# Order of the ScalarE work inside the per-tile attention loop: softmax exponentials of the next tile against evacuation of the turned weights

A Trainium2 kernel in raw Bass, reviewed for correctness before it was run.

## The reference

~~~python
import numpy as np
import jax
import jax.numpy as jnp
def _softmax(x, axis=-1):
    return jax.nn.softmax(x, axis=axis)
def _gelu(x):
    return jax.nn.gelu(x, approximate=True)
def _silu(x):
    return jax.nn.silu(x)
def _sigmoid(x):
    return jax.nn.sigmoid(x)
def _layernorm(x, axis=-1, eps=1e-05):
    m = jnp.mean(x, axis=axis, keepdims=True)
    v = jnp.var(x, axis=axis, keepdims=True)
    return (x - m) / jnp.sqrt(v + eps)
def _scatter_add(tgt, idx, src, axis=0):
    return tgt.at[idx].add(src)
def _segment_sum(src, seg, n):
    return jax.ops.segment_sum(src, seg, n)
kernel_name = 'mk_xattn_seq_d1_seqx_r2_51e4e8'
def setup_inputs(seed: int=0):
    np.random.seed(seed)
    _w = jnp.asarray
    def _rec_inputs():
        import jax
        import jax.numpy as jnp
        _rk = jax.random.key(seed)
        x = -0.0001548 + 1 * jax.random.normal(jax.random.fold_in(_rk, 1), (4, 2048, 640), jnp.float32)
        _lenS = 2048 - jax.random.randint(jax.random.fold_in(_rk, 7), (4,), 0, max(1, 2048 // 4) + 1, jnp.int32)
        _lenS2 = 154 - jax.random.randint(jax.random.fold_in(_rk, 8), (4,), 0, max(1, 154 // 4) + 1, jnp.int32)
        _ctx_768P = jax.random.normal(jax.random.fold_in(_rk, 11), (4, 16, 384), jnp.float32)
        _ctx_768c = jax.random.dirichlet(jax.random.fold_in(_rk, 511), 0.3 * jnp.ones((16,), jnp.float32), (4, 154))
        _ctx_768t = jnp.einsum('bsk,bkd->bsd', _ctx_768c, _ctx_768P)
        _ctx_768t = _ctx_768t * jax.lax.rsqrt(jnp.mean(jnp.square(_ctx_768t)) + 1e-12) * 0.953939
        ctx_768 = 0.00141353 + 0.998943 * (_ctx_768t + 0.3 * jax.random.normal(jax.random.fold_in(_rk, 611), (4, 154, 384), jnp.float32))
        return (x, ctx_768)
    x, ctx_768 = _rec_inputs()
    def _L0_xattn_setup():
        import jax, jax.numpy as jnp
        import numpy as np
        HEADS = 8
        NUM_TOKENS = 4
        CROSS_ATTENTION_DIM = 384
        def _mha(q, k, v, heads=HEADS):
            B, Sq, H = q.shape
            Sk = k.shape[1]
            d = H // heads
            qh = q.reshape(B, Sq, heads, d).transpose(0, 2, 1, 3)
            kh = k.reshape(B, Sk, heads, d).transpose(0, 2, 1, 3)
            vh = v.reshape(B, Sk, heads, d).transpose(0, 2, 1, 3)
            scores = jnp.einsum('bhqd,bhkd->bhqk', qh, kh) * jnp.asarray(d, q.dtype) ** (-0.5)
            probs = jax.nn.softmax(scores, axis=-1)
            out = jnp.einsum('bhqk,bhkd->bhqd', probs, vh)
            return out.transpose(0, 2, 1, 3).reshape(B, Sq, H)
        key = jax.random.key(seed)
        ks = jax.random.split(key, 10)
        B, S, H, CAD, T = (4, 512, 640, CROSS_ATTENTION_DIM, NUM_TOKENS)
        sc = 0.02
        return {'hidden_states': jax.random.normal(ks[0], (B, S, H), jnp.float32), 'encoder_hidden_states': jax.random.normal(ks[1], (B, 77 + T, CAD), jnp.float32), 'Wq': jax.random.normal(ks[2], (H, H), jnp.float32) * sc, 'Wk': jax.random.normal(ks[3], (CAD, H), jnp.float32) * sc, 'Wv': jax.random.normal(ks[4], (CAD, H), jnp.float32) * sc, 'Wq_ca': jax.random.normal(ks[5], (T, H), jnp.float32) * sc, 'Wk_ca': jax.random.normal(ks[6], (CAD, H), jnp.float32) * sc, 'Wv_ca': jax.random.normal(ks[7], (CAD, H), jnp.float32) * sc, 'Wout': jax.random.normal(ks[8], (H, H), jnp.float32) * sc, 'b_out': jnp.zeros((H,), jnp.float32)}
    _L0_xattn_all = _L0_xattn_setup()
    _L0_xattn_in = {k: v for k, v in _L0_xattn_all.items() if k in ('Wq', 'Wk', 'Wv', 'Wq_ca', 'Wk_ca', 'Wv_ca', 'Wout', 'b_out')}
    del _L0_xattn_all
    return {'x': x, 'ctx_768': ctx_768, 'L0_xattn_Wq': _L0_xattn_in['Wq'], 'L0_xattn_Wk': _L0_xattn_in['Wk'], 'L0_xattn_Wv': _L0_xattn_in['Wv'], 'L0_xattn_Wq_ca': _L0_xattn_in['Wq_ca'], 'L0_xattn_Wk_ca': _L0_xattn_in['Wk_ca'], 'L0_xattn_Wv_ca': _L0_xattn_in['Wv_ca'], 'L0_xattn_Wout': _L0_xattn_in['Wout'], 'L0_xattn_b_out': _L0_xattn_in['b_out']}
def reference(x, ctx_768, L0_xattn_Wq, L0_xattn_Wk, L0_xattn_Wv, L0_xattn_Wq_ca, L0_xattn_Wk_ca, L0_xattn_Wv_ca, L0_xattn_Wout, L0_xattn_b_out):
    import jax
    import jax.numpy as jnp
    def _L0_xattn_ref(hidden_states, encoder_hidden_states, Wq, Wk, Wv, Wq_ca, Wk_ca, Wv_ca, Wout, b_out):
        import jax, jax.numpy as jnp
        import numpy as np
        HEADS = 8
        NUM_TOKENS = 4
        CROSS_ATTENTION_DIM = 384
        def _mha(q, k, v, heads=HEADS):
            B, Sq, H = q.shape
            Sk = k.shape[1]
            d = H // heads
            qh = q.reshape(B, Sq, heads, d).transpose(0, 2, 1, 3)
            kh = k.reshape(B, Sk, heads, d).transpose(0, 2, 1, 3)
            vh = v.reshape(B, Sk, heads, d).transpose(0, 2, 1, 3)
            scores = jnp.einsum('bhqd,bhkd->bhqk', qh, kh) * jnp.asarray(d, q.dtype) ** (-0.5)
            probs = jax.nn.softmax(scores, axis=-1)
            out = jnp.einsum('bhqk,bhkd->bhqd', probs, vh)
            return out.transpose(0, 2, 1, 3).reshape(B, Sq, H)
        residual = hidden_states
        unet_size = residual.shape[1]
        end_pos = encoder_hidden_states.shape[1] - NUM_TOKENS
        enc = encoder_hidden_states[:, :end_pos, :]
        ca = encoder_hidden_states[:, end_pos:, :]
        query = hidden_states @ Wq
        keyt = enc @ Wk
        valt = enc @ Wv
        hs = _mha(query, keyt, valt)
        ca_q1 = jnp.einsum('btc,th->bch', ca, Wq_ca)
        indices = np.linspace(0, CROSS_ATTENTION_DIM - 1, unet_size).astype(np.int64)
        ca_q1 = ca_q1[:, indices, :]
        ca_hs1 = _mha(ca_q1, residual, residual)
        ca_q2 = ca_hs1 @ Wq
        ca_k2 = ca @ Wk_ca
        ca_v2 = ca @ Wv_ca
        ca_hs2 = _mha(ca_q2, ca_k2, ca_v2)
        out = hs + ca_hs2
        out = out @ Wout + b_out
        out = out + residual
        return out
    x = _L0_xattn_ref(x, ctx_768, L0_xattn_Wq, L0_xattn_Wk, L0_xattn_Wv, L0_xattn_Wq_ca, L0_xattn_Wk_ca, L0_xattn_Wv_ca, L0_xattn_Wout, L0_xattn_b_out)
    return x
_drawn_inputs = setup_inputs
def setup_inputs(seed=0):
    import zlib
    import numpy as np
    out = dict(_drawn_inputs(seed))
    spreads = {'L0_xattn_b_out': (0.0, 0.1)}
    factors = {'L0_xattn_Wq': 8.0, 'L0_xattn_Wk': 8.0, 'L0_xattn_Wq_ca': 8.0, 'L0_xattn_Wk_ca': 8.0}
    for name, (base, spread) in spreads.items():
        noise = np.random.default_rng([zlib.crc32(name.encode()), seed]).standard_normal(out[name].shape)
        drawn = base * np.exp(spread * noise) if base else spread * noise
        out[name] = jnp.asarray(drawn.astype(out[name].dtype))
    for name, factor in factors.items():
        out[name] = (out[name] * factor).astype(out[name].dtype)
    return out
~~~

## The kernel before

This version passed the check below.

Parts that the change does not touch are left out, as marked.

~~~python
from contextlib import ExitStack
import numpy as np
import concourse.bass as bass
from concourse import mybir
F32 = mybir.dt.float32
F32R = mybir.dt.float32r
ACT = mybir.ActivationFunctionType
ALU = mybir.AluOpType
AX_X = mybir.AxisListType.X
B, S, HID = 4, 2048, 640
HEADS, DH = 8, 80
CAD, TOK, CTX = 384, 4, 154
KEYS = CTX - TOK
SCALE = float(DH) ** -0.5
P = 128
KT = HID // P
CT = CAD // P
CHUNK = 512
CHUNKS = S // CHUNK
ST = CHUNK // P
NST = S // P
VW = DH + 1
REM = KEYS - P
GRP = 4
HT = HEADS * TOK
HALF = HID // 2
BH = B * HT
ROW_OF = np.linspace(0, CAD - 1, S).astype(np.int64)
WIN0 = [int(ROW_OF[CHUNK * i]) for i in range(CHUNKS)]
WIN = max(int(ROW_OF[CHUNK * i + CHUNK - 1]) - WIN0[i] + 1 for i in range(CHUNKS))
TILE_HEADS = [[h for h in range(HEADS) if h * DH < (j + 1) * P and (h + 1) * DH > j * P] for j in range(KT)]
PAIRS = [(j, h) for j in range(KT) for h in TILE_HEADS[j]]
PAIR_AT = {jh: n for n, jh in enumerate(PAIRS)}
BANK_HEADS = [[0, 1, 2], [3, 4, 5], [6, 7]]
# ... lines 35 to 42 left out
RUNS = score_runs()
SLOTS = S // P
def turns():
    order = [("x", 0, kt) for kt in range(KT)] + [("q", 0, j) for j in range(KT)] + [("gather", 0)]
    for s in range(SLOTS):
        c, t = divmod(s, ST)
        ahead = c + 1 < CHUNKS
# ... lines 50 to 64 left out
X_EARLY = [[], [0, 1], [2, 3], []]
X_LATE = [[], [], [4], []]
GATHER_AT = 1
T_USE, T_USED, T_COPIED = turns()
T_HIGH = {}
# ... lines 70 to 72 left out
T_HIGHS = len(T_HIGH)
START = 1
G_ORDER = [("x", 0, 0), ("x", 1, 1), ("x", 2, 0), ("x", 3, 1), ("x", 4, 0)]
G_USE, G_TOTAL = {}, [0, 0]
# ... lines 77 to 79 left out
def constants():
# ... lines 81 to 97 left out
    spread = np.tile(np.eye(TOK, dtype=np.float32), (1, 3 * HEADS))
# ... lines 99 to 109 left out
def cross_attention(nc, x, ctx, Wq, Wk, Wv, Wq_ca, Wk_ca, Wv_ca, Wout, b_out,
                    c_ident, c_head_of, c_block_of, c_pick, c_rem_of, c_last_row, c_hi_lo, c_spread, out):
    with ExitStack() as stack:
        def sb(name, shape, dt=F32):
            return stack.enter_context(nc.sbuf_tensor(name, shape, dt))
        def sem(name):
            return stack.enter_context(nc.semaphore(name))
# ... lines 117 to 128 left out
        vw2_all = nc.dram_tensor("vw2_all", (3 * HT + 2, B, HID), F32, kind="Internal").ap()
# ... lines 130 to 181 left out
        ps_t = stack.enter_context(nc.psum_tensor("ps_t", [P, 2, 512], F32))
        ps_s = stack.enter_context(nc.psum_tensor("ps_s", [P, 3, 512], F32))
        ps_w = stack.enter_context(nc.psum_tensor("ps_w", [P, 3, 512], F32))
# ... lines 185 to 217 left out
        SETUP_LOADS = 17
        KV_LOADS = 5
# ... lines 220 to 231 left out
        def _(sp):
# ... lines 233 to 251 left out
            with sp.Fori(0, B) as b:
# ... lines 253 to 287 left out
                for c in range(CHUNKS):
# ... lines 289 to 291 left out
                    if 1 <= c < CHUNKS - 1:
                        sp.wait_ge(y_ready, START + b * SLOTS + c * ST)
                        load_x(c + 1, (c + 1) % 2)
        @block.tensor
        def _(pe):
# ... lines 297 to 349 left out
            with pe.Fori(0, B) as b:
# ... lines 351 to 452 left out
                pe.wait_ge(v_rem_in, 16 * GRP * (b + 1))
                tile0, chunk0 = b * SLOTS, b * CHUNKS
                def turn_for_q(c, kts):
                    if 0 in kts:
                        pe.wait_ge(xc_in[c % 2], 16 * (b * CHUNKS + 2 + c // 2 + 1))
                    for kt in kts:
                        use = ("x", c, kt)
                        pe.wait_ge(t_free[bank_of(use)], before(b, use))
                        turn_x(c % 2, kt, bank_of(use), t_full)
                def queries(c):
                    if c:
                        pe.wait_ge(ot_low, tile0 + c * ST - 1)
                    for j in range(KT):
                        use = ("q", c, j)
                        if j == 0:
                            pe.wait_ge(t_free[bank_of(use)], before(b, use))
                            pe.wait_ge(t_free[1 - bank_of(use)], before(b, ("q", c, 1)))
                        elif j > 1:
                            pe.wait_ge(t_free[bank_of(use)], before(b, use))
                        cols = slice(j * P, (j + 1) * P)
                        for kt in range(KT):
                            last = mm3(ps_t[:, bank_of(use), :], wq_h[:, kt, cols], wq_l[:, kt, cols], xt_h[:, kt, :],
                                       xt_l[:, kt, :], kt == 0, kt == KT - 1)
                        last.then_inc(t_full[bank_of(use)], 1)
                def gather(c):
                    use = ("gather", c)
                    pe.wait_ge(pick_in, 16 * (chunk0 + c + 1))
                    pe.wait_ge(p2c_ready, chunk0 + c + 1)
                    pe.wait_ge(t_free[bank_of(use)], before(b, use))
                    mm(ps_t[0:3 * HT, bank_of(use), :], p2_chunk[:, :], pick[:, :], True, True).then_inc(t_full[bank_of(use)], 1)
                def tile_scores(s):
                    c, t = divmod(s, ST)
                    if s:
                        pe.wait_ge(p_ready, tile0 + s)
                    seen = None
                    for bank, j, h0, hs in RUNS:
                        if t == 0:
                            pe.wait_ge(t_free[bank_of(("q", c, j))], copied(b, ("q", c, j)))
                        c0 = (h0 - BANK_HEADS[bank][0]) * KEYS
                        at = PAIR_AT[(j, h0)]
                        rows = slice(t * P, (t + 1) * P)
                        last = mm3(ps_s[:, bank, c0:c0 + hs * KEYS], qt_h[:, j, rows], qt_l[:, j, rows],
                                   keys_h[:, at:at + hs, :].rearrange("p h k -> p (h k)"),
                                   keys_l[:, at:at + hs, :].rearrange("p h k -> p (h k)"), bank != seen, True)
                        seen = bank
                    last.then_inc(s_full, 1)
                def turn_weights(s, parts):
                    if parts[0] == 0:
                        if s:
                            pe.wait_ge(ot_low, tile0 + s)
                        pe.wait_ge(p_ready, tile0 + s + 1)
                    else:
                        pe.wait_ge(rem_ready, tile0 + s + 1)
                    for part in parts:
                        use = ("p", s, part)
                        bank = bank_of(use)
                        pe.wait_ge(t_free[bank], before(b, use))
                        if part < 2:
                            for q in range(GRP):
                                last = turned(ps_t[:, bank, q * P:(q + 1) * P], probs[:, GRP * part + q, 0:P])
                        else:
                            for r in range(2):
                                last = turned(ps_t[0:GRP * REM, bank, r * P:(r + 1) * P],
                                              probs_rem[:, GRP * r:GRP * (r + 1), :].rearrange("p q k -> p (q k)"))
                        last.then_inc(t_full[bank], 1)
                def values(s):
                    banks = (2, 0)
                    for r in range(2):
                        use = ("p", s, r)
                        pe.wait_ge(t_free[bank_of(use)], copied(b, use))
                        if r == 1:
                            pe.wait_ge(ya_ready, START + tile0 + s)
                        for q in range(GRP):
                            h = GRP * r + q
                            mm(ps_w[:, banks[r], q * VW:(q + 1) * VW], probs_t[:, h, :], v_main[:, h, :], q == 0, False)
                    use = ("p", s, 2)
                    pe.wait_ge(t_free[bank_of(use)], copied(b, use))
                    for r in range(2):
                        mm(ps_w[:, banks[r], 0:GRP * VW], probs_t[0:GRP * REM, HEADS + r, :],
                           v_rem[:, r, :, :].rearrange("p q v -> p (q v)"), False, True).then_inc(ov_full, 1)
                def turn_o(s):
                    pe.wait_ge(on_ready, tile0 + s + 1)
                    for bank in range(2):
                        pe.wait_ge(t_free[bank], before(b, ("o", s, bank)))
                    for j in range(KT):
                        last = turned(ps_t_flat[:, j * P:(j + 1) * P], o_norm[:, j * P:(j + 1) * P])
                        if j in (3, 4):
                            last.then_inc(t_full[j - 3], 1)
                def project(s, half, kts=range(KT)):
                    c, t = divmod(s, ST)
                    if kts[0]:
                        pass
                    elif half == 0:
                        pe.wait_ge(ot_low, tile0 + s + 1)
                        if t == 0:
                            pe.wait_ge(t_free[bank_of(("gather", c))], copied(b, ("gather", c)))
                    else:
                        pe.wait_ge(y_ready, START + tile0 + s)
                    cols = slice(half * HALF, (half + 1) * HALF)
                    for kt in kts:
                        rows = slice(kt * P, (kt + 1) * P)
                        mm3(ps_w[:, half, 0:HALF], ot_h[:, s % 2, rows], ot_l[:, s % 2, rows], wo_h[:, kt, cols],
                            wo_l[:, kt, cols], kt == 0, False)
                    if kts[-1] == KT - 1:
                        mm(ps_w[:, half, 0:HALF], p2_rows[:, c % 2, t * P:(t + 1) * P], vw2_b[:, cols], False,
                           True).then_inc(y_full, 1)
                turn_for_q(0, range(KT))
                queries(0)
                gather(0)
                tile_scores(0)
                pe.wait_ge(vw2_in, 16 * (b + 1))
                for s in range(SLOTS):
                    c, t = divmod(s, ST)
                    if s + 1 < SLOTS:
                        if t == ST - 1:
                            queries(c + 1)
                        tile_scores(s + 1)
                    turn_weights(s, (0, 1))
                    if s:
                        project(s - 1, 0)
                    turn_weights(s, (2,))
                    if c + 1 < CHUNKS:
                        turn_for_q(c + 1, X_EARLY[t])
                    values(s)
                    if c + 1 < CHUNKS:
                        turn_for_q(c + 1, X_LATE[t])
                        if t == GATHER_AT:
                            gather(c + 1)
                    if s:
                        project(s - 1, 1, range(0, 2))
                    turn_o(s)
                    if s:
                        project(s - 1, 1, range(2, KT))
                project(SLOTS - 1, 0)
                project(SLOTS - 1, 1)
        @block.scalar
        def _(act):
            copy, exp = ACT.Copy, ACT.Exp
            act.wait_ge(su_dve, 6)
            act.wait_ge(vw2_out, 16)
            with act.Fori(0, B) as b:
                act.wait_ge(enc_full, b + 1)
                nc.scalar.activation(enc_t[:, :, :].rearrange("p c k -> p (c k)"), ps_t[:, 0, 0:CT * KEYS], copy).then_inc(enc_ready, 1)
                act.wait_ge(kv_full, b + 1)
                for half in range(2):
                    nc.scalar.activation(v_main[:, half * GRP:(half + 1) * GRP, 0:DH],
                                         ps_w[:, half, 0:HALF].rearrange("p (h d) -> p h d", h=GRP), copy)
                    tail = (ps_s[0:REM, 2, 0:HALF], ps_t[0:REM, 1, 0:HALF])[half]
                    last = nc.scalar.activation(v_tail[:, half * HALF:(half + 1) * HALF], tail, copy)
                last.then_inc(vals_ready, 1)
                with act.Fori(0, CHUNKS // 2) as ip:
                    for k in range(2):
                        n = b * CHUNKS + ip * 2 + k
                        for use in G_ORDER:
                            _, kt, bank = use
                            act.wait_ge(gt_full[bank], g_turn(n, use) + 1)
                            if kt < KT - 1:
                                act.wait_ge(gx_used, n * (KT - 1) + kt + 1)
                            else:
                                act.wait_ge(g_full, START + n)
                            nc.scalar.activation(xt_h[:, kt, :], ps_t[:, bank, :], copy).then_inc(gx_high, 1)
                def head(h, k):
                    hh = b * HEADS + h
                    for st in range(NST):
                        act.wait_ge(sc_full, START + hh * NST + st + 1)
                        act.wait_ge(w_used, hh * NST + st + 1)
                        nc.scalar.activation(caw[:, st % 4, :], ps_w[:, st % 2, 0:CAD], exp, scale=SCALE).then_inc(w_ready, 1)
                    act.wait_ge(w_used, (hh + 1) * NST + 4)
                    nc.scalar.activation(hsu[0:VW, k, :], ps_s[0:VW, 2, 0:CAD], copy).then_inc(hsu_ready, 1)
                with act.Fori(0, HEADS // 2) as hp:
                    head(hp * 2, 0)
                    head(hp * 2 + 1, 1)
                act.wait_ge(s2_ready, START + b + 1)
                nc.scalar.activation(p2[:, :, :], s2[:, :, :], exp, scale=SCALE).then_inc(e2_ready, 1)
                tile0 = b * SLOTS
                def high(dst, use):
                    act.wait_ge(t_full[bank_of(use)], filled(b, use))
                    nc.scalar.activation(dst, ps_t[:, bank_of(use), :], copy).then_inc(t_high, 1)
                def turned_weights(dst, src, use):
                    act.wait_ge(t_full[bank_of(use)], filled(b, use))
                    nc.scalar.activation(dst, src, copy).then_inc(t_free[bank_of(use)], 1)
                def weights(s):
                    act.wait_ge(nmax_ready, tile0 + s + 1)
                    for h in range(HEADS):
                        bank, c = h // 3, h % 3
                        last = nc.scalar.activation(probs[:, h, :], ps_s[:, bank, c * KEYS:(c + 1) * KEYS], exp,
                                                    bias=neg_max[:, s % 2, h:h + 1], scale=SCALE)
                    last.then_inc(p_ready, 1)
                def store(s):
                    act.wait_ge(y_ready, START + tile0 + s + 1)
                    act.dma_start(out_rows[bass.ds(tile0 + s, 1)].rearrange("a p n -> p (a n)"),
                                  o_tile[:, s % 2, :]).then_inc(stored[s % 2], 16)
                for kt in range(KT):
                    high(xt_h[:, kt, :], ("x", 0, kt))
                for j in range(KT):
                    high(qt_h[:, j, :], ("q", 0, j))
                weights(0)
                for s in range(SLOTS):
                    c, t = divmod(s, ST)
                    if t == ST - 1 and c + 1 < CHUNKS:
                        for j in range(KT):
                            high(qt_h[:, j, :], ("q", c + 1, j))
                    use = ("p", s, 0)
                    turned_weights(probs_t[:, 0:GRP, :], ps_t[:, bank_of(use), :].rearrange("p (r s) -> p r s", r=GRP), use)
                    use = ("p", s, 2)
                    turned_weights(probs_t[0:GRP * REM, HEADS:HEADS + 2, :],
                                   ps_t[0:GRP * REM, bank_of(use), 0:2 * P].rearrange("p (r s) -> p r s", r=2), use)
                    if s + 1 < SLOTS:
                        weights(s + 1)
                    if s > 1:
                        store(s - 2)
                    if c + 1 < CHUNKS:
                        for kt in X_EARLY[t] + X_LATE[t]:
                            high(xt_h[:, kt, :], ("x", c + 1, kt))
                    for bank in range(2):
                        act.wait_ge(t_full[bank], filled(b, ("o", s, bank)))
                    nc.scalar.activation(ot_h[:, s % 2, :], ps_t_flat[:, 0:HID], copy).then_inc(ot_high, 1)
                store(SLOTS - 2)
                store(SLOTS - 1)
            for k in range(2):
                act.wait_ge(stored[k], START + 16 * B * SLOTS // 2)
        @block.vector
        def _(dve):
            v = nc.vector
            dve.wait_ge(su_in, 16 * SETUP_LOADS)
            steps = Steps(dve, dve_setup, 0, 0)
            for started in (s2_ready, y_ready, ya_ready, z_free, hsu_ready, g_ready, g_full, sc_full, *gt_free, *t_free, *stored):
                dve.sem_inc(started, START)
            dve.sem_inc(gx_used, KT - 1)
            dve.sem_inc(w_used, 4)
            v.memset(p2_rows[3 * HT:3 * HT + 2, :, :].bitcast(F32), 1.0)
            v.memset(v_main[:, :, DH:VW], 1.0)
            v.memset(m2[:, :, :, :], 0.0)
            steps.done(v.memset(v_rem[:, :, :, :], 0.0))
            v.tensor_copy(m2[:, :, :, HT:HT + 1], last_row[:, :].unsqueeze(1).unsqueeze(1).broadcast_to([VW, HEADS, B, 1]))
            for r in range(2):
                v.tensor_copy(v_rem[:, r, :, DH], rem_of[:, :])
            steps.done(v.tensor_copy(wq_h[:, :, :], stage_w))
            v.tensor_tensor(wq_l[:, :, :], stage_w, wq_h[:, :, :], ALU.subtract)
            dve.wait_ge(su_pe, 1)
            for j, src in enumerate((ps_t_flat, ps_s_flat, ps_w_flat)):
                v.tensor_copy(wq_t[j], src[:, 0:HID])
            n = CT * B * TOK + KT * TOK
            steps.done(v.tensor_copy(small_t, ps_s[:, 2, 0:n]))
            wg_src = wqca_t.unsqueeze(2).broadcast_to([P, KT, HEADS, TOK])
            wg_mask = head_of[:, :, :].unsqueeze(3).broadcast_to([P, KT, HEADS, TOK])
            steps.done(v.tensor_tensor(wg_full.rearrange("p k (h t) -> p k h t", h=HEADS), wg_src, wg_mask, ALU.mult))
            for r in range(3):
                last = v.tensor_copy(wg_h[:, :, r * HT:(r + 1) * HT], wg_full)
            steps.done(last)
            for r in range(3):
                last = v.tensor_tensor(wg_l[:, :, r * HT:(r + 1) * HT], wg_full, wg_h[:, :, 0:HT], ALU.subtract)
            last.then_inc(su_dve, 1)
            dve.wait_ge(su_pe, 2)
            v.tensor_copy(wq_t[3], ps_t_flat[:, 0:HID])
            v.tensor_copy(wq_t[4], ps_s_flat[:, 0:HID])
            steps.done(v.tensor_copy(kv2_t[:, :, :, :].rearrange("p a j n -> p (a j n)"), ps_w[:, 0, 0:2 * KT * B * TOK]))
            for j in range(KT):
                mask = head_of[:, j, :].unsqueeze(1).unsqueeze(3).broadcast_to([P, B, HEADS, TOK])
                k2, v2 = (kv2_t[:, a, j, :].rearrange("p (b t) -> p b t", b=B).unsqueeze(2).broadcast_to([P, B, HEADS, TOK])
                          for a in range(2))
                v.tensor_tensor(k2_bd[:, j, :].rearrange("p (b h t) -> p b h t", b=B, h=HEADS), k2, mask, ALU.mult)
                for r in range(3):
                    last = v.tensor_tensor(v2_bd[:, j, :, r * HT:(r + 1) * HT].rearrange("p b (h t) -> p b h t", h=HEADS),
                                           v2, mask, ALU.mult)
            last.then_inc(su_dve, 1)
            dve.wait_ge(su_pe, 3)
            for a in range(2):
                last = v.tensor_copy(m2[0:DH, a * 4:(a + 1) * 4, :, 0:HT],
                                     ps_s[0:DH, a, :].rearrange("p (h b n) -> p h b n", h=4, b=B))
            last.then_inc(su_dve, 1)
            dve.wait_ge(su_wout_in, 16)
            steps.done(v.tensor_copy(wo_h[:, :, :], stage_w))
            v.tensor_tensor(wo_l[:, :, :], stage_w, wo_h[:, :, :], ALU.subtract)
            for pair in range(B // 2):
                dve.wait_ge(su_pe, 4 + pair)
                for a, src in enumerate((ps_t, ps_w)):
                    dst = vw2[0:3 * HT, 2 * pair + a, :].rearrange("p (a n) -> p a n", a=2)
                    steps.done(v.tensor_copy(dst, src[0:3 * HT, 0:2, 0:HALF]))
                    low = slice(HT, 2 * HT)
                    last = v.tensor_tensor(vw2[low, 2 * pair + a, :].rearrange("p (a n) -> p a n", a=2),
                                           src[low, 0:2, 0:HALF], vw2[low, 2 * pair + a, :].rearrange("p (a n) -> p a n", a=2),
                                           ALU.subtract)
                last.then_inc(su_dve, 1)
            rows = slice(3 * HT, 3 * HT + 2)
            steps.done(v.tensor_copy(vw2[rows, 0, :], bias_in))
            steps.done(v.tensor_tensor(bias_tmp, bias_in, vw2[rows, 0, :], ALU.subtract))
            steps.done(v.tensor_scalar(bias_tmp, bias_tmp, hi_lo[rows, 1:2], None, ALU.mult))
            steps.done(v.scalar_tensor_tensor(bias_in, vw2[rows, 0, :], hi_lo[rows, 0:1], bias_tmp, ALU.mult, ALU.add))
            for b in range(B):
                last = v.tensor_copy(vw2[rows, b, :], bias_in)
            last.then_inc(su_dve, 1)
            def low_x(b, n, k, order, turn, high, free):
                for use in order[0:KT]:
                    _, kt, bank = use
                    dve.wait_ge(high, n * KT + kt + 1)
                    v.tensor_tensor(xt_l[:, kt, :], ps_t[:, bank, :], xt_h[:, kt, :], ALU.subtract).then_inc(free[bank], 1)
            with dve.Fori(0, B) as b:
                dve.wait_ge(kv_full, b + 1)
                steps = Steps(dve, dve_batch, b, 1)
                v.memset(g[3 * HT:3 * HT + 1, :].bitcast(F32), 1.0)
                v.memset(xh[:, :, :, DH:VW], 1.0).then_inc(ones_set, 1)
                for at, (j, h) in enumerate(PAIRS):
                    v.tensor_scalar(keys_h[:, at, :], ps_s[:, j // 3, j % 3 * KEYS:(j % 3 + 1) * KEYS],
                                    head_of[:, j, h:h + 1], None, ALU.mult)
                steps.done(v.tensor_copy(ca_all[:, :], ps_w[0:3 * HT, 2, 0:CAD]))
                steps.close()
                for at, (j, h) in enumerate(PAIRS):
                    v.scalar_tensor_tensor(keys_l[:, at, :], ps_s[:, j // 3, j % 3 * KEYS:(j % 3 + 1) * KEYS],
                                           head_of[:, j, h:h + 1], keys_h[:, at, :], ALU.mult, ALU.subtract)
                low = slice(HT, 2 * HT)
                v.tensor_tensor(ca_all[low, :], ps_w[low, 2, 0:CAD], ca_all[low, :], ALU.subtract).then_inc(keys_ready, 1)
                with dve.Fori(0, CHUNKS // 2) as ip:
                    for k in range(2):
                        i = ip * 2 + k
                        n = b * CHUNKS + i
                        low_x(b, n, k, G_ORDER, g_turn, gx_high, gt_free)
                        dve.wait_ge(g_full, START + n + 1)
                        at = bass.ds(i * CHUNK, CHUNK)
                        v.tensor_copy(g[0:3 * HT, at], ps_w[0:3 * HT, 0, :]).then_inc(g_high, 1)
                        dve.wait_ge(g_high, n + 1)
                        low = slice(2 * HT, 3 * HT)
                        v.tensor_tensor(g[low, at], ps_w[low, 0, :], g[low, at], ALU.subtract).then_inc(g_ready, 1)
                def set_head(h, k):
                    v.tensor_scalar(ca_head[0:3 * HT, k, :], ca_all[:, :],
                                    block_of[:, bass.ds(h, 1)] if not isinstance(h, int) else block_of[:, h:h + 1],
                                    None, ALU.mult).then_inc(head_set, 1)
                def maxima(h, k):
                    first = (b * HEADS + h) * 2 * CT
                    for u in range(2 * CT):
                        dve.wait_ge(max_full, first + u + 1)
                        src = ps_t if u % 2 else ps_s
                        v.tensor_reduce(unit_max[:, k, u:u + 1], src[:, 0:2, :], mybir.AxisListType.XY, ALU.max).then_inc(max_free, 1)
                    dve.wait_ge(max_free, first + 2 * CT)
                    v.tensor_reduce(row_max[:, k, :], unit_max[:, k, :].rearrange("p (c a) -> p c a", a=2), AX_X, ALU.max).then_inc(rmax_ready, 1)
                    dve.wait_ge(rmax_t, b * HEADS + h + 1)
                    v.tensor_scalar(ca_head[3 * HT:3 * HT + 1, k, :], ps_w[0:1, 2, 0:CAD], -1.0, None, ALU.mult).then_inc(head_ready, 1)
                def add_head(h):
                    hh = b * HEADS + h
                    dve.wait_ge(z_full, hh + 1)
                    z = ps_w[0:WIN, 2, 0:CHUNKS * (HT + 1)].rearrange("p (w n) -> p w n", w=CHUNKS)
                    v.reciprocal(z_rec[:, :], z[:, :, HT]).then_inc(z_rec_ready, 1)
                    dve.wait_ge(z_rec_ready, hh + 1)
                    first = isinstance(h, int) and h == 0
                    v.tensor_tensor((s2 if first else z_norm)[:, :, :], z[:, :, 0:HT],
                                    z_rec[:, :].unsqueeze(2).broadcast_to([WIN, CHUNKS, HT]), ALU.mult).then_inc(z_free, 1)
                    dve.wait_ge(z_free, START + hh + 1)
                    if not first:
                        dve.wait_ge(s2_added, b * (HEADS - 1) + h - 1)
                        v.tensor_tensor(s2[:, :, :], s2[:, :, :], z_norm[:, :, :], ALU.add).then_inc(s2_added, 1)
                def head(h, k, first):
                    dve.wait_ge(sc_full, START + (b * HEADS + h) * NST)
                    set_head(h + 1, 1 - k)
                    if not first:
                        add_head(h - 1)
                    maxima(h + 1, 1 - k)
                set_head(0, 0)
                maxima(0, 0)
                head(0, 0, True)
                head(1, 1, False)
                with dve.Fori(1, HEADS // 2 - 1) as hp:
                    head(hp * 2, 0, False)
                    head(hp * 2 + 1, 1, False)
                head(HEADS - 2, 0, False)
                add_head(HEADS - 2)
                add_head(HEADS - 1)
                dve.wait_ge(s2_added, (b + 1) * (HEADS - 1))
                steps = Steps(dve, dve_p2, b, 4)
                by_head = lambda a: a[:, :, :].rearrange("p w (h t) -> p (w h) t", t=TOK)
                spread_t = s2_max[:, :].unsqueeze(2).broadcast_to([WIN, CHUNKS * HEADS, TOK])
                steps.done(v.tensor_reduce(s2_max[:, :], by_head(s2), AX_X, ALU.max))
                v.tensor_tensor(by_head(s2), by_head(s2), spread_t, ALU.subtract).then_inc(s2_ready, 1)
                dve.wait_ge(e2_ready, b + 1)
                steps.done(v.tensor_reduce(s2_max[:, :], by_head(p2), AX_X, ALU.add))
                steps.done(v.reciprocal(s2_max[:, :], s2_max[:, :]))
                steps.done(v.tensor_tensor(by_head(p2), by_head(p2), spread_t, ALU.mult))
                for r in range(3):
                    last = v.tensor_copy(p2_rep[:, :, r, :], p2[:, :, :])
                last.then_inc(p2_ready, 1)
                steps.close()
                tile0 = b * SLOTS
                steps = Steps(dve, dve_tile, b, CHUNKS + 3 * SLOTS)
                dve.wait_ge(p2_ready, b + 1)
                def low(dst, high_part, use):
                    dve.wait_ge(t_high, b * T_HIGHS + T_HIGH[use] + 1)
                    v.tensor_tensor(dst, ps_t[:, bank_of(use), :], high_part, ALU.subtract).then_inc(t_free[bank_of(use)], 1)
                def pick_window(c):
                    v.tensor_copy(p2_chunk[:, :], p2_rep[:, c, :, :].rearrange("p r n -> p (r n)")).then_inc(p2c_ready, 1)
                def picked(c):
                    use = ("gather", c)
                    dve.wait_ge(t_full[bank_of(use)], filled(b, use))
                    steps.done(v.tensor_copy(p2_rows[0:3 * HT, c % 2, :], ps_t[0:3 * HT, bank_of(use), :]))
                    low_rows = slice(2 * HT, 3 * HT)
                    v.tensor_tensor(p2_rows[low_rows, c % 2, :], ps_t[low_rows, bank_of(use), :], p2_rows[low_rows, c % 2, :],
                                    ALU.subtract).then_inc(t_free[bank_of(use)], 1)
                def maximum(s):
                    dve.wait_ge(s_full, tile0 + s + 1)
                    v.tensor_reduce(neg_max[:, s % 2, 0:6].rearrange("p (a h) -> p a h", a=2),
                                    ps_s[:, 0:2, 0:3 * KEYS].rearrange("p a (h k) -> p a h k", h=3), AX_X, ALU.max)
                    steps.done(v.tensor_reduce(neg_max[:, s % 2, 6:8], ps_s[:, 2, 0:2 * KEYS].rearrange("p (h k) -> p h k", h=2),
                                               AX_X, ALU.max))
                    v.tensor_scalar(neg_max[:, s % 2, :], neg_max[:, s % 2, :], -SCALE, None, ALU.mult).then_inc(nmax_ready, 1)
                def remaining(s):
                    dve.wait_ge(p_ready, tile0 + s + 1)
                    v.tensor_copy(probs_rem[:, :, :], probs[:, :, P:KEYS]).then_inc(rem_ready, 1)
                def turned_weights(s):
                    use = ("p", s, 1)
                    dve.wait_ge(t_full[bank_of(use)], filled(b, use))
                    v.tensor_copy(probs_t[:, GRP:HEADS, :],
# ... lines 862 to 871 left out
                def add_rows(s, half):
                    c, t = divmod(s, ST)
                    if half == 0:
                        dve.wait_ge(stored[s % 2], START + 16 * (b * (SLOTS // 2) + s // 2))
                    dve.wait_ge(y_full, (tile0 + s) * 2 + half + 1)
                    cols = slice(half * HALF, (half + 1) * HALF)
# ... lines 878 to 885 left out
                maximum(0)
                for s in range(SLOTS):
                    c, t = divmod(s, ST)
                    remaining(s)
                    if t == ST - 1 and c + 1 < CHUNKS:
                        for j in range(KT):
                            low(qt_l[:, j, :], qt_h[:, j, :], ("q", c + 1, j))
                    if s + 1 < SLOTS:
                        maximum(s + 1)
                    turned_weights(s)
# ... lines 896 to 910 left out
                    if s:
                        add_rows(s - 1, 1)
                add_rows(SLOTS - 1, 0)
                add_rows(SLOTS - 1, 1)
                steps.close()
_INS = ["x", "ctx_768", "L0_xattn_Wq", "L0_xattn_Wk", "L0_xattn_Wv", "L0_xattn_Wq_ca", "L0_xattn_Wk_ca",
        "L0_xattn_Wv_ca", "L0_xattn_Wout", "L0_xattn_b_out"]
_CONSTS = ["ident", "head_of", "block_of", "pick", "rem_of", "last_row", "hi_lo", "spread"]
def kernel(**inputs):
# ... lines 920 to 924 left out
    for name, a in [(n, inputs[n]) for n in _INS] + [(n, consts[n]) for n in _CONSTS]:
        a = np.ascontiguousarray(a)
        arrays[f"in_{name}_dram"] = a
        args.append(nc.dram_tensor(f"in_{name}_dram", a.shape, mybir.dt.from_np(a.dtype), kind="ExternalInput").ap())
    out = nc.dram_tensor("out_dram", (B, S, HID), F32, kind="ExternalOutput").ap()
# ... lines 930 to 933 left out
~~~

## The change

In the main tile loop, ScalarE now computes the exponentials of tile s+1 right after it has copied out the first group of turned softmax weights of tile s. It no longer waits first for the turned remainder keys. Those come late, because TensorE runs half a projection before it turns them, so ScalarE should fill that gap and `p_ready` should rise earlier. The next tile's scores and maxima can then start sooner, with the arithmetic unchanged.

~~~diff
--- before.py
+++ after.py
@@ -653,13 +653,13 @@
                         for j in range(KT):
                             high(qt_h[:, j, :], ("q", c + 1, j))
                     use = ("p", s, 0)
                     turned_weights(probs_t[:, 0:GRP, :], ps_t[:, bank_of(use), :].rearrange("p (r s) -> p r s", r=GRP), use)
+                    if s + 1 < SLOTS:
+                        weights(s + 1)
                     use = ("p", s, 2)
                     turned_weights(probs_t[0:GRP * REM, HEADS:HEADS + 2, :],
                                    ps_t[0:GRP * REM, bank_of(use), 0:2 * P].rearrange("p (r s) -> p r s", r=2), use)
-                    if s + 1 < SLOTS:
-                        weights(s + 1)
                     if s > 1:
                         store(s - 2)
                     if c + 1 < CHUNKS:
                         for kt in X_EARLY[t] + X_LATE[t]:
~~~

## The check

The check is the build for the chip, then a run in the instruction-level simulator with its race detector on. The run must end, and the outputs must be finite and agree with the reference within bounds. The ways it can end:

A. it passes
B. a data race: two accesses to the same memory (SBUF, PSUM or DRAM) that nothing orders, a PSUM bank conflict among them
C. a semaphore race: a wait that different increments can meet, or an increment or clear that is not ordered with a wait and can change what the wait sees
D. deadlock or hang: instructions wait on each other for ever, whether the build finds the cycle, the simulator stops, or the run times out
E. NaN or inf turns up in an output or on the way
F. wrong values: finite, but they differ from the reference by more than the check allows
G. a read of memory that was never written or still holds another tile's data, or an access out of bounds
H. the build refuses the kernel: no space, an operand or instruction that the hardware rules do not allow, or a check of the builder such as low-precision accumulation
I. the chip stops the program with an error

## The review, before the run

The change moves `weights(s + 1)` ahead of the ScalarE wait on `("p", s, 2)`. That wait was also the guard on `probs`, so each hazard it covered needs a new proof.

**`probs`, heads 0 to 3, columns 0:P.** TensorE reads them in part 0 of `turn_weights(s, (0, 1))`. ScalarE has passed `act.wait_ge(t_full[bank_of(use)], filled(b, use))` for `("p", s, 0)`, so these reads are over. Safe.

**`probs`, columns P:KEYS.** VectorE reads them in `remaining(s)`, which stands before `maximum(s + 1)` in the same in-order queue. `weights(s + 1)` waits for `nmax_ready` at `tile0 + s + 2`, raised by `maximum(s + 1)`. Safe.

**`probs`, heads 4 to 7, columns 0:P.** TensorE reads them in part 1, `turned(ps_t[:, bank, q * P:(q + 1) * P], probs[:, GRP * part + q, 0:P])`. `probs` has no tile-parity index, so `weights(s + 1)` writes the same bytes. ScalarE holds two facts at that point.
- `t_full` for part 0 is raised by the last part-0 transpose. Part 1 is issued after it and raises its own count, which this wait does not reach.
- `nmax_ready >= tile0 + s + 2` comes from `maximum(s + 1)`, which waits for `s_full >= tile0 + s + 2`. That is raised in `tile_scores(s + 1)`, which TensorE issues before `turn_weights(s, (0, 1))`. VectorE waits for part 1 only in `turned_weights(s)`, after `maximum(s + 1)`.

With s = 0, b = 0: ScalarE waits for part 0 of tile 0 and `nmax_ready >= 2`. Both can hold while TensorE is still at part 1's `t_free` wait or inside its four transposes. The exponentials for h = 4..7 then overwrite weights not yet turned.

In the old order the wait on `("p", s, 2)` covered this, because TensorE issues part 2 after part 1. The bank assignment in the omitted `turns()` cannot help, since part 1 follows part 0 on TensorE whichever bank it uses. The pattern recurs for every s with s + 1 < SLOTS.

**Timing.** ScalarE first copies 512 columns and runs four exponentials before it touches head 4. By the Trainium skill's ScalarE page that is well over a microsecond. TensorE would normally have finished four transposes, so the values may come out right. That is timing and not an order, and a race detector that follows semaphores will report it.

**`probs_rem`.** `p_ready` now rises before part 2 has been read, so `remaining(s + 1)` could threaten `probs_rem`. VectorE must produce `o_norm` of tile s from `ov_full` before its next trip, and `ov_full` follows part 2 on TensorE. The lines are omitted, but this order is likely. Probably safe.

**`ps_s`.** `tile_scores(s + 2)` still waits for `p_ready` at `tile0 + s + 2`, after the exponentials have read the scores. Safe.

**`neg_max`.** The two halves alternate by `s % 2`, and the next write of a half lies behind scores that wait for `p_ready`. Safe.

**`probs_t`.** The part-0 copy of tile s+1 waits for transposes that follow `values(s)` on TensorE. Safe.

**Deadlock.** `nmax_ready` for s+1 needs `tile_scores(s + 1)`, which needs `p_ready` at `tile0 + s + 1`, from the previous trip. At a chunk end it also needs the query copies, which ScalarE makes at the top of the trip. Part 2 on TensorE needs the part-0 copy to free its bank, and that copy still precedes `weights(s + 1)`. No cycle.

**Counts.** There is still one `p_ready` per tile from one engine, and the `t_free` and `t_full` counts are unchanged. Shapes, dtypes and operands are untouched, so the build and numerics do not change.

The place of least trust is the write of `probs[:, 4:8, :]` in `weights(s + 1)` against part 1 of `turn_weights(s, (0, 1))`.

A 0.05, B 0.90, C 0.01, D 0.01, E 0.00, F 0.02, G 0.01, H 0.00, I 0.00

Forecast: B

## The result

The version failed with a data race.

~~~text
RaceCondition: Single-core race (core 0)
WRITE(probs) without proper synchronization with prior op READ(probs) which is PE instruction #868, but this WRITE is only synchronized with PE instructions through #867.
Prior Instruction I-1694 :  PE Matmult wait:S[t_free0]>=R[PE_tmp_1691] out=[dt.float32@ps_t_set:[[1024, 128], [1, 128]]] in=[dt.float32@ident_set:[[128, 128], [1, 128]], dt.float32@probs_set+600:[[1200, 128], [1, 128]]] start_tensor_calc=True stop_tensor_calc=True is_transpose=True tile_size=(128, 128) tile_position=(0, 0) 
Current Instruction I-4088 : ACT Activation out=[dt.float32@probs_set+600:[[1200, 128], [1, 150]]] in=[dt.float32@ps_s_set+662:[[1536, 128], [1, 150]], dt.float32@neg_max_set+12:[[16, 128], [1, 1]], 0.11180339887498948, 0] func=ActivationFunctionType.Exp 
~~~

## The repair

A later version passed the same check. Against the failing version:

~~~diff
--- before.py
+++ after.py
@@ -626,18 +626,21 @@
                 nc.scalar.activation(p2[:, :, :], s2[:, :, :], exp, scale=SCALE).then_inc(e2_ready, 1)
                 tile0 = b * SLOTS
                 def high(dst, use):
                     act.wait_ge(t_full[bank_of(use)], filled(b, use))
                     nc.scalar.activation(dst, ps_t[:, bank_of(use), :], copy).then_inc(t_high, 1)
                 def turned_weights(dst, src, use):
                     act.wait_ge(t_full[bank_of(use)], filled(b, use))
                     nc.scalar.activation(dst, src, copy).then_inc(t_free[bank_of(use)], 1)
                 def weights(s):
+                    if s:
+                        use = ("p", s - 1, 1)
+                        act.wait_ge(t_full[bank_of(use)], filled(b, use))
                     act.wait_ge(nmax_ready, tile0 + s + 1)
                     for h in range(HEADS):
                         bank, c = h // 3, h % 3
                         last = nc.scalar.activation(probs[:, h, :], ps_s[:, bank, c * KEYS:(c + 1) * KEYS], exp,
                                                     bias=neg_max[:, s % 2, h:h + 1], scale=SCALE)
                     last.then_inc(p_ready, 1)
                 def store(s):
                     act.wait_ge(y_ready, START + tile0 + s + 1)
                     act.dma_start(out_rows[bass.ds(tile0 + s, 1)].rearrange("a p n -> p (a n)"),
~~~

## Why

`probs` has one copy for all tiles. `weights(s + 1)` writes all eight heads, while `turn_weights(s, (0, 1))` may still have to read tile s from the same bytes.

The old order protected them. ScalarE waited for `("p", s, 2)` before `weights(s + 1)`. TensorE issues part 2 after part 1, so that wait implied that heads 4 to 7 had been turned. After the query copies that some trips begin with, the change left two waits ahead of the exponentials in trip s.

- The wait for `("p", s, 0)` covers TensorE up to the last transpose of part 0.
- The wait for `nmax_ready` leads through `maximum(s + 1)` to `s_full`, and so to `tile_scores(s + 1)`. TensorE issues those scores before either part, so this wait reaches no further than the first one.

The message can be decoded.

- The read is at `probs_set+600` with a row of 1200. With 150 keys per head, 600 / 150 = 4, so it is head 4, columns 0 to 127. In `probs[:, GRP * part + q, 0:P]` that is part 1, q = 0.
- The write also starts at 600 and covers 150 columns, the whole of head 4.
- Its input at `ps_s_set+662` is 512 + 150, which is bank 1, third 1, and `h // 3, h % 3` gives that for h = 4.
- `neg_max_set+12` is 8 + 4, the odd half, so the written tile is odd. The message does not say which odd tile.

The first transpose of part 1 is PE #868, and ScalarE was ordered only through #867. In code order the matmul before #868 is the last transpose of part 0, which raises the `t_full` that ScalarE had waited for. Coverage therefore ends exactly between the two parts. Heads 0 to 3 are safe, and head 4 is the first uncovered write. Heads 5 to 7 are exposed in the same way, although the tool names only head 4.

The repair adds three lines to `weights`: the guard `if s:`, `use = ("p", s - 1, 1)` and `act.wait_ge(t_full[bank_of(use)], filled(b, use))`. Called as `weights(s + 1)`, it waits for part 1 of tile s. That count is raised by the last of part 1's four transposes, and the Trainium skill's TensorE page says matmuls complete in program order. All four reads are therefore finished before any exponential writes.

This is a cure, because a real wait now stands between the reads and the write. The semaphore and the count are the ones VectorE already waits for in its `turned_weights(s)`, so no new increment is needed. The guard is there because tile 0 of a batch has no earlier tile in that batch.

The repair leaves the reordering in place. Before the exponentials ScalarE waits for part 1 but still not for part 2, which for s > 0 comes after `project(s - 1, 0)`. The existing `nmax_ready` wait and the exponentials themselves are unchanged and are not part of the cure.

The repaired version passed the same check with the moved call. That run also found nothing against the other points of the new order: `probs_rem`, `ps_s`, and a cycle through the part-2 bank.

The run does not show whether any value would have come out wrong, because it stopped at the race. No timing of either version is shown, so the gain from the new order is unknown. Going back to the old order would also remove the fault, since that version passed.

## On a chip

Possibly: the engines run in parallel and order each other only through semaphores (the Trainium skill's architecture overview), so if TensorE lags far enough, it can turn weights of tile s+1 for heads 4 to 7 and the output is silently wrong. The window is probably narrow, since ScalarE writes four heads before it reaches head 4 and TensorE needs only four transposes. No chip run is shown.

## The review in hindsight

The review named the fault and the letter. The deciding step was to split `probs` by head and by column and to ask of each piece which wait covers its readers. That showed heads 0 to 3 covered by the part-0 wait, the tail columns covered by VectorE's queue order, and heads 4 to 7 covered by nothing.

It then followed `nmax_ready` back to `tile_scores(s + 1)` and found that this point lies before part 1 on TensorE. The tool's "only synchronized with PE instructions through #867" puts the limit later, at the end of part 0, which is the reach of the part-0 wait, and the reported read is the first transpose of part 1, at head 4.

It also kept timing apart from order: it said that the values may come out right and that the detector would still object. Its judgement that `probs_rem` was probably safe, that `ps_s` was safe and that there was no deadlock is consistent with the repaired version, which keeps the new order and passes.

One detail went unproved: it says TensorE may still be "at part 1's `t_free` wait" when ScalarE starts, without tracing who frees that bank. The verdict does not need it, because transposes still in flight are enough.

## What to carry to other kernels

When a call moves ahead of a wait, list everything that wait had ordered as a side effect, not only the data it names. Here a wait for part 2 also guarded the buffer that part 1 was reading. For a buffer with a single copy, divide it by reader and look for a wait that covers all of that reader's instructions on each piece; a semaphore raised by an earlier instruction on the same engine proves nothing about a later one. If the early start is wanted, check the readers engine by engine for a wait on their completion: the repaired version adds one for TensorE's part 1, while `nmax_ready` already covers VectorE's `remaining(s)`.
